# A change to a kernel

A Trainium2 kernel in raw Bass. Each change is traced through the code before it is run; then its result is given, and at the end why.

## The inputs

From the reference program:

~~~python
kernel_name = 'mk_adaln_d2_jaxref_r8_e8c1d2'
~~~

The reference program's inputs, by name, type and shape:

~~~text
L0_attn_x: float32 [8, 1024, 128]
L0_attn_W_in: float32 [128, 512]
L0_attn_conv_w: float32 [256, 1, 4]
L0_attn_conv_b: float32 [256]
L0_attn_W_x: float32 [256, 33]
L0_attn_W_dt: float32 [1, 256]
L0_attn_b_dt: float32 [256]
L0_attn_A_log: float32 [256, 16]
L0_attn_D_param: float32 [256]
L0_attn_W_out: float32 [256, 128]
L0_ffn_router_w: float32 [128, 8]
L0_ffn_w1: float32 [8, 128, 128]
L0_ffn_w2: float32 [8, 128, 128]
L0_ffn_shared_gate_up: float32 [128, 256]
L0_ffn_shared_down: float32 [128, 128]
L0_ffn_shared_gate_w: float32 [128, 1]
L0_c: float32 [8, 128]
L0_wmod: float32 [128, 768]
L1_attn_W_in: float32 [256, 128]
L1_attn_conv_w: float32 [128, 3]
L1_attn_W_x: float32 [96, 128]
L1_attn_W_dt: float32 [128, 64]
L1_attn_b_dt: float32 [128]
L1_attn_A_log: float32 [128, 16]
L1_attn_D_param: float32 [128]
L1_attn_W_C: float32 [128, 16]
L1_attn_W_out: float32 [128, 128]
L1_ffn_gate_w: float32 [8, 128]
L1_ffn_gate_b: float32 [8]
L1_ffn_expert_w: float32 [8, 128, 128]
L1_ffn_expert_b: float32 [8, 128]
L1_c: float32 [8, 128]
L1_wmod: float32 [128, 768]
~~~

## The kernel

This version passes the check below. Parts that the changes do not touch are left out, as marked.

~~~python
from contextlib import ExitStack
import concourse.bass as bass
from concourse import mybir
F32 = mybir.dt.float32
ALU = mybir.AluOpType
ACT = mybir.ActivationFunctionType
AX = mybir.AxisListType
P = 128
NB = 8
T = 1024
D = 128
DI = 256
NS = 16
NE = 8
R1 = 64
TILES = T // P
CH = 512
NC = T // CH
TPC = CH // P
H0 = DI // P
SHI = 4
SLO = NS // SHI
R = P // SLO
KPH = P // R
TAPS0 = 4
TAPS1 = 3
GATE_MIN = 0.25
EPS = 1e-5
MB = 3
HALF = KPH * SHI
# ... lines 31 to 34 left out
HR = 4
CR = 3
DR = 5
def adaln_blocks(nc, x_in, w, rows0_dram, rows1_dram, comb0_dram, comb1_dram, gates_dram, out):
    with ExitStack() as ctx:
        def sb(name, shape):
            return ctx.enter_context(nc.sbuf_tensor(name, shape, F32))
        def ps(name, shape):
            return ctx.enter_context(nc.psum_tensor(name, shape, F32))
        per = {}
        counted = []
        def sem(name, per_pass=True):
            s = ctx.enter_context(nc.semaphore(name))
            per[s.name] = 0
            if per_pass:
                counted.append(s)
            return s
        def at(s, t, n):
            return t * per[s.name] + n + 1
# ... lines 54 to 102 left out
        hTc = sb("hTc", [P, T + 4])
        xs = sb("xs", [P, H0, T])
        zs = sb("zs", [P, H0, T])
        xs1 = sb("xs1", [P, T])
        zs1 = sb("zs1", [P, T])
        conv0_bc = zs[:, 0, :].rearrange("p (k d) -> p k d", k=TAPS0)
        conv1_bc = zs[:, 1, 0:TAPS1 * D].rearrange("p (k d) -> p k d", k=TAPS1)
        xdbl = sb("xdbl", [1 + 2 * NS, T])
        dt = sb("dt", [P, H0, T])
        dtx = sb("dtx", [P, H0, T])
        dt1 = sb("dt1", [P, T])
        dtx1 = sb("dtx1", [P, T])
        gate_tmp = dtx[:, 0, :]
        b_rep = sb("b_rep", [P, NC, SHI, CH])
# ... lines 117 to 200 left out
        s_xr2 = sem("s_xr2")
        s_lg = sem("s_lg")
        s_route = sem("s_route")
        s_ex = sem("s_ex")
        s_sg = sem("s_sg")
        s_combT = sem("s_combT")
        s_combT_act = sem("s_combT_act")
        s_crow = [sem(f"s_crow{i}") for i in range(3)]
        s_h1 = sem("s_h1")
        s_h1a = sem("s_h1a")
        s_sh = sem("s_sh")
        s_hw = sem("s_hw")
        s_hws = sem("s_hws")
        s_hwu = sem("s_hwu")
        s_hw1 = sem("s_hw1")
        s_ffn = sem("s_ffn")
        s_xr1 = sem("s_xr1")
        s_xo = sem("s_xo")
        s_store = [sem(f"s_store{c}") for c in range(NC)]
        N_CONST = 9 + NE + 1 + KPH + SLO + TAPS0 + TAPS1
        N_COPIED = 6
        N_MODS = N_COPIED + 4 + 4
        N_SETUP = N_MODS + 3 * 2 + 3 * 4
        IN0, SCAN0, ROUTE0, MOE0, IN1, SCAN1, TAIL1, MOE1 = \
            "in0", "scan0", "route0", "moe0", "in1", "scan1", "tail1", "moe1"
        LAG = {IN0: 0, SCAN0: 1, ROUTE0: 1, MOE0: 2, IN1: 2, SCAN1: 2, TAIL1: 3, MOE1: 3}
        STEPS = S0 + S1
        N_IN0, N_MOE1, N_IN1, N_MOE0 = range(4)
        NORM_MODS = {N_MOE0: (0, 3, ROUTE0), N_MOE1: (1, 3, MOE1), N_IN1: (1, 0, IN1), N_IN0: (0, 0, IN0)}
        IN_1 = {("xs", c): 2 * H0 + c for c in range(NC)} | {("zs", c): 2 * H0 + NC + c for c in range(NC)}
        IN_0 = {(what, c, m): c * (2 * H0 + 2 * NC) + H0 * k + m
                for c in range(NC) for k, what in enumerate(("xs", "zs")) for m in range(H0)}
        XDBL_1 = {c: 1 + c for c in range(NC)}
        XDBL_0 = {0: 0, 1: 1 + NC}
        DTPRE_1 = {c: H0 + c for c in range(NC)}
        DTPRE_0 = {(c, m): c * (H0 + NC) + m for c in range(NC) for m in range(H0)}
        N_ROUTE = (21, 19)
        ROUTE_FIRST = (N_ROUTE[1], 0)
        ROUTE_ORDER = (1, 0)
        EXP0 = NE + 1
        END1 = {NC - 1: 0} | {c: c + 1 for c in range(NC - 1)}
        Y0 = 1
        PLAN = []
        def plan(stage, engine, step, piece, *args):
            PLAN.append((step, stage, engine, piece, args))
        def plan_norm(stage, pos, steps):
            plan(stage, "dve", steps[0], "stats", pos)
            plan(stage, "pool", steps[1], "rstd", pos)
            for c in range(NC):
                plan(stage, "act", steps[2], "norm", pos, c)
                plan(stage, "pe", steps[3], "xnT", pos, c)
                plan(stage, "act", steps[4], "hT", pos, c)
        def plan_router(stage, f, steps):
            plan(stage, "pe", steps[0], "lg", f)
            plan(stage, "dve", steps[1], "route_max", f)
            plan(stage, "act", steps[2], "ex", f)
            plan(stage, "dve", steps[3], "route_first", f)
            plan(stage, "dve", steps[4], "route_second", f)
            for c in range(NC):
                plan(stage, "pe", steps[5], "combT", f, c)
                plan(stage, "act", steps[6], "combT", f, c)
                plan(stage, "sp", steps[6], "comb_store", f, c)
        def plan_end1(stage, c, steps):
            plan(stage, "dve", steps[0], "y_sum1", c)
            plan(stage, "pe", steps[1], "out1", c)
            plan(stage, "dve", steps[2], "gate1", c)
            plan(stage, "pe", steps[3], "out1_T", c)
            plan(stage, "dve", steps[4], "residual1", c)
        plan_end1(TAIL1, NC - 1, (-1, 0, 1, 2, 3))
        for c in range(NC - 1):
            o = S0 + HALF * (c + 1)
            plan_end1(SCAN1, c, (o + 2, o + 5, o + 6, o + 9, o + 10))
        plan(SCAN0, "sp", 0, "gate_load", 0)
        plan(SCAN0, "sp", 0, "fill_b", 0, 1)
        plan(MOE0, "sp", 0, "gate_load", 1)
        plan(MOE1, "sp", 0, "gate_load", 2)
        plan(SCAN0, "pool", 4, "w_gate")
        for c in range(NC):
            for p in range((NE + 2) // 2):
                s = 4 * (c * (NE + 2) // 2 + p)
                for e in (2 * p, 2 * p + 1):
                    plan(MOE0, "pe", s, "h1", c, e)
                    if e < EXP0:
                        plan(MOE0, "act", s + 1, "silu_h", c, e)
                    if e < NE:
                        plan(MOE0, "dve", s + 3, "hw0", c, e)
                        plan(MOE0, "pe", s + 4, "second0", c, e)
                    if e < EXP0:
                        n = c * EXP0 + e - 3
                        cc, ee = n // EXP0, n % EXP0
                        r = 0 if n < 0 else 4 * (cc * (NE + 2) // 2 + ee // 2) + 3 + (ee == NE)
                        plan(MOE0, "sp", r, "comb_rep", c * EXP0 + e)
            plan(MOE0, "dve", s + 3, "shared", c)
            plan(MOE0, "pool", s + 4, "hws", c)
            plan(MOE0, "pe", s + 5, "second0", c, NE)
            plan(MOE0, "dve", s + 7, "scale", 0, c)
            plan(MOE0, "pool", s + 8, "moe_sum", 0, c)
            plan(SCAN0, "sp", s + 8, "load_again", c)
        plan_norm(MOE1, N_MOE1, (36, 37, 39, 46, 47))
        plan_router(MOE1, 1, (48, 49, 50, 51, 52, 61, 61))
        plan_norm(IN1, N_IN1, (45, 46, 48, 50, 51))
        for c in range(NC):
            plan(IN1, "pe", 52 + c, "in1", "xs", c)
            plan(IN1, "act", 53 + c, "silu1", "xs", c)
        for c in range(NC):
            plan(IN1, "pe", 55, "dtpre1", c)
            plan(IN1, "act", 56, "relu_abs1", c)
        for c in range(NC):
            plan(IN1, "pe", 57, "xdbl1", c)
            plan(IN1, "act", 57, "xdbl1", c)
        plan(IN1, "act", 57, "soft1")
        for c in range(NC):
            plan(IN1, "dve", 59, "step1", c)
            plan(IN1, "pool", 60, "dtx1", c)
        for c in range(NC):
            plan(IN1, "pe", 58, "in1", "zs", c)
            plan(IN1, "act", 59, "silu1", "zs", c)
        for c in range(NC):
            plan(IN1, "pe", 60, "cmat", c)
            plan(IN1, "act", 60, "cmat", c)
        plan(IN1, "sp", 55, "rows1")
        plan(IN1, "sp", 55, "fill_b", 1, 0)
        plan(SCAN1, "sp", S0, "fill_b", 1, 1)
        plan(IN0, "sp", 2, "load_x")
        plan_norm(IN0, N_IN0, (30, 31, 33, 39, 40))
        IN0_STEPS = ({"xs": 42, "xs_act": 45, "zs": 48, "zs_act": 49, "xdbl": 46, "dtpre": (50, 52), "soft": 66},
                     {"xs": 67, "xs_act": 71, "zs": 72, "zs_act": 73, "xdbl": 76, "dtpre": (78, 78), "soft": 79})
        for c, at_step in enumerate(IN0_STEPS):
            for m in range(H0):
                plan(IN0, "pe", at_step["xs"] + m, "in0", "xs", c, m)
                plan(IN0, "act", at_step["xs_act"], "silu0", "xs", c, m)
            for m in range(H0):
                plan(IN0, "pe", at_step["zs"], "in0", "zs", c, m)
                plan(IN0, "act", at_step["zs_act"], "silu0", "zs", c, m)
            plan(IN0, "pe", at_step["xdbl"], "xdbl0", c)
            plan(IN0, "act", at_step["xdbl"] + 1, "xdbl0", c)
            plan(IN0, "sp", at_step["xdbl"] + 1, "rows0", c)
            for m in range(H0):
                plan(IN0, "pe", at_step["dtpre"][m], "dtpre0", c, m)
                plan(IN0, "act", at_step["dtpre"][m] + 1, "relu_abs0", c, m)
            plan(IN0, "act", at_step["soft"], "soft0", c)
            for m in range(H0):
                plan(IN0, "dve", at_step["soft"] + 2 + m, "step0", c, m)
                plan(IN0, "pool", at_step["soft"] + 3 + m, "dtx0", c, m)
        plan(IN0, "sp", S0 + 14, "fill_c")
        plan(IN0, "sp", S0 + HALF + 4, "fill_b", 0, 0)
        for c in range(NC):
            s = S0 + 12 * c
            plan(MOE1, "pe", s + 1, "bias1", c)
            for e in range(NE):
                r = s + 1 + (5 * e) // 4
                plan(MOE1, "pool", r, "hw1", c, e)
                plan(MOE1, "pe", r + 1, "second1", c, e)
                plan(MOE1, "sp", r - 4 if c or e > 2 else s - 2, "comb_rep", NC * EXP0 + c * NE + e)
            plan(MOE1, "dve", s + 12, "scale", 1, c)
            plan(MOE1, "pool", s + 13, "moe_sum", 1, c)
            plan(MOE1, "sp", s + 13, "store", c)
        plan_norm(ROUTE0, N_MOE0, (76, 77, 79, 81, 82))
        plan_router(ROUTE0, 0, (83, 84, 85, 86, 88, 91, 92))
        for i in range(NC * H0):
            plan(SCAN0, "dve", HALF * (i + 1) + 3, "y_sum0", i)
            plan(SCAN0, "pool", HALF * (i + 1) + 4, "y_gated", i)
        for c, o in enumerate((41, 74)):
            plan(SCAN0, "pe", o, "out0", c)
            plan(SCAN0, "dve", o + 1, "residual0", c)
        AHEAD = {"dve": 0, "act": DR - 1, "pool": -1, "pe": -2, "sp": 2 * SHI}
        beside = {}
        for step, stage, engine, piece, args in sorted(PLAN, key=lambda p: p[0]):
            n = step + AHEAD[engine]
            n = min(max(n, -1), S0 - 1 if stage == IN1 else STEPS - 1)
            beside.setdefault((engine, n), []).append((stage, piece, args))
        def pieces(engine, n):
            return beside.get((engine, n), [])
        SIGNALS = {
            ("dve", "stats"): lambda pos: [(s_stats, 2)],
            ("dve", "route_max"): lambda f: [(s_route, 3)],
            ("dve", "route_first"): lambda f: [(s_route, 3 + 5)],
            ("dve", "route_second"): lambda f: [(s_route, N_ROUTE[f] - 11)],
            ("dve", "hw0"): lambda c, e: [(s_hw, 1)],
            ("dve", "shared"): lambda c: [(s_sh, 1)],
            ("dve", "scale"): lambda f, c: [(s_ffn, 1)],
            ("dve", "step0"): lambda c, m: [(s_dt, 1)],
            ("dve", "step1"): lambda c: [(s_dt, 1)],
            ("dve", "y_sum0"): lambda i: [(s_y1, 1)],
            ("dve", "y_sum1"): lambda c: [(s_cy, 1), (s_y1, 1)],
            ("dve", "residual0"): lambda c: [(s_xr0, 1)],
            ("dve", "gate1"): lambda c: [(s_o1, 1)],
            ("dve", "residual1"): lambda c: [(s_xr2, 1)],
            ("dve", SCAN0): lambda: [(s_u, S0), (s_scan, S0), (s_carry, S0 // SHI // NC)],
            ("dve", SCAN1): lambda: [(s_u, S1), (s_scan, S1), (s_carry, S1 // SHI // NC)],
            ("pool", "rstd"): lambda pos: [(s_rstd, 4)],
            ("pool", "w_gate"): lambda: [(s_wg, 1)],
            ("pool", "dtx0"): lambda c, m: [(s_dtx, 1)],
            ("pool", "dtx1"): lambda c: [(s_dtx, 1)],
            ("pool", "y_gated"): lambda i: [(s_y2, 1)],
            ("pool", "hw1"): lambda c, e: [(s_hw1, 1)],
            ("pool", "hws"): lambda c: [(s_hws, 1)],
            ("pool", "moe_sum"): lambda f, c: [(s_xo if f else s_xr1, 1)],
            ("pool", SCAN0): lambda: [(s_hc, S0)],
            ("pool", SCAN1): lambda: [],
            ("act", "norm"): lambda pos, c: [(s_xn, 1)],
            ("act", "hT"): lambda pos, c: [(s_hT, 1)],
            ("act", "silu0"): lambda what, c, m: [(s_in_act, 1)],
            ("act", "silu1"): lambda what, c: [(s_in_act, 1)],
            ("act", "xdbl0"): lambda c: [(s_xdbl_act, 1)],
            ("act", "xdbl1"): lambda c: [(s_xdbl_act, 1)],
            ("act", "cmat"): lambda c: [(s_cmat, 1)],
            ("act", "relu_abs0"): lambda c, m: [(s_pre, 2)],
            ("act", "relu_abs1"): lambda c: [(s_pre, 2)],
            ("act", "soft0"): lambda c: [(s_soft, 2)],
            ("act", "soft1"): lambda: [(s_soft, 2)],
            ("act", "ex"): lambda f: [(s_ex, 1)] + ([(s_sg, 1)] if f == 0 else []),
            ("act", "combT"): lambda f, c: [(s_combT_act, 1)],
            ("act", "silu_h"): lambda c, e: [(s_h1a, 1)],
            ("act", SCAN0): lambda: [(s_da, S0)],
            ("act", SCAN1): lambda: [(s_da, S1)],
            ("pe", "xnT"): lambda pos, c: [(s_xnT, 1)],
            ("pe", "in0"): lambda what, c, m: [(s_in, 1)],
            ("pe", "in1"): lambda what, c: [(s_in, 1)],
            ("pe", "xdbl0"): lambda c: [(s_xdbl, 1)],
            ("pe", "xdbl1"): lambda c: [(s_xdbl, 1)],
            ("pe", "cmat"): lambda c: [(s_cpe, 1)],
            ("pe", "dtpre0"): lambda c, m: [(s_dtpre, 1)],
            ("pe", "dtpre1"): lambda c: [(s_dtpre, 1)],
            ("pe", "lg"): lambda f: [(s_lg, 1)],
            ("pe", "combT"): lambda f, c: [(s_combT, 1)],
# ... lines 427 to 432 left out
            ("pe", "out1_T"): lambda c: [(s_o1T, 1)],
            ("pe", SCAN0): lambda: [(s_dtxrep, S0 // SHI), (s_hsum, S0)],
            ("pe", SCAN1): lambda: [(s_dtxrep, S1 // SHI), (s_hsum, S1)],
            ("sp", "load_x"): lambda: [(s_x, 16)],
            ("sp", "load_again"): lambda c: [(s_again[c], 16)],
# ... lines 438 to 444 left out
            ("sp", "store"): lambda c: [(s_store[c], 16)],
            ("sp", SCAN0): lambda: [(s_dtrep[i], S0 // SHI // 2 * SLO * 16) for i in range(2)],
            ("sp", SCAN1): lambda: [(s_dtrep[i], S1 // SHI // 2 * SLO * 16) for i in range(2)],
        }
        given = [SIGNALS[engine, piece](*args) for _, _, engine, piece, args in PLAN]
        given += [SIGNALS[engine, stage]() for engine in AHEAD for stage in (SCAN0, SCAN1)]
        for s, n in sum(given, []):
            per[s.name] += n
        def stand_in(eng, t, so_far, engine, piece, args):
            for s, n in SIGNALS[engine, piece](*args):
                eng.wait_ge(s, at(s, t, so_far.get(s.name, 0)))
                eng.sem_inc(s, n)
        def add_up(so_far, engine, piece, args):
            for s, n in SIGNALS[engine, piece](*args):
                so_far[s.name] = so_far.get(s.name, 0) + n
        def seq_slice(b):
            return slice(b, b + 1) if isinstance(b, int) else bass.ds(b, 1)
        PASSES = [(t, {st for st in LAG if 0 <= t - LAG[st] < NB}) for t in range(NB + max(LAG.values()))]
        HEAD = [p for p in PASSES if p[0] < max(LAG.values())]
        TAIL = [p for p in PASSES if p[0] >= NB]
        FULL = set(LAG)
        def passes(eng, one_pass):
            for t, have in HEAD:
                one_pass(t, have)
            with eng.Fori(max(LAG.values()), NB) as t:
                one_pass(t, FULL)
            for t, have in TAIL:
                one_pass(t, have)
        def bank_use(piece, args):
            if piece == "xnT":
                return ("norm",) + args, s_hT, NC * args[0] + args[1] + 1
            if piece in ("in1", "in0"):
                idx = (IN_1 if piece == "in1" else IN_0)[args]
                return ("in", idx), s_in_act, idx + 1
            if piece in ("xdbl1", "xdbl0"):
                idx = (XDBL_1 if piece == "xdbl1" else XDBL_0)[args[0]]
                return ("xdbl", idx), s_xdbl_act, idx + 1
            if piece == "cmat":
                return ("cmat", args[0]), s_cmat, args[0] + 1
            if piece in ("dtpre1", "dtpre0"):
                idx = DTPRE_1[args[0]] if piece == "dtpre1" else DTPRE_0[args]
                return ("dtpre", idx), s_pre, 2 * (idx + 1)
            if piece == "lg":
                return ("lg",) + args, s_route, ROUTE_FIRST[args[0]] + (1 if args[0] else 3)
# ... lines 489 to 518 left out
        before = {}
        for n, (name, _, _) in enumerate(uses):
            free = [i for i in range(MB) if holder[i] is None or n >= last.get(uses[holder[i]][0], -1)]
            i = min(free, key=lambda k: order[k])
            bank[name], before[name] = i, holder[i]
            holder[i], order[i] = n, last.get(name, n)
        def claim(pe, t, name):
            if before[name] is not None:
                _, s, n = uses[before[name]]
                pe.wait_ge(s, at(s, t, n))
            else:
                _, s, n = uses[holder[bank[name]]]
                if not isinstance(t, int) or t:
                    pe.wait_ge(s, at(s, t - 1, n))
            return mm[:, bank[name], :]
        def bank_of(name):
            return mm[:, bank[name], :]
# ... lines 536 to 546 left out
        N_LOAD = 16 * len(loads)
        @block.sync
        def _(sp_):
# ... lines 550 to 555 left out
            def value(v):
                return v if isinstance(v, int) else sp_.compute_val(v)
            def wait_all(*pairs):
                pairs = [(s, value(v)) for s, v in pairs]
                for s, v in pairs:
                    sp_.wait_ge(s, v)
# ... lines 562 to 573 left out
            def rep_rows(dst, rows, row0, s_done, cols):
                for a in range(SLO):
                    sp_.dma_start(dst[R * a:R * a + R],
                                  rows[row0 + SHI * a:row0 + SHI * a + SHI, cols].partition_broadcast(R)
                                  ).then_inc(s_done, 16)
            def gate_load(t, g):
                s, n = ((s_wg, 0), (s_ffn, 0), (s_ffn, 0))[g]
                wait_all((s, at(s, t, n)))
                stage = (SCAN0, MOE0, MOE1)[g]
                dst = gate_b[:, g - 1:g, :] if g else gate_a[:]
                sp_.dma_start(dst, gates_dram[g, seq_slice(t - LAG[stage]), :].partition_broadcast(P)
                              ).then_inc(s_gate[g], 16)
            def fill_b(t, lay, c):
                cols = slice(CH * c, CH * c + CH)
                if lay:
                    wait_all((s_rows1, at(s_rows1, t, 16)), (s_u, at(s_u, t, S0 // NC * (c + 1))))
                    rep_rows(b_rep[:, c, :, :], rows1_dram, 0, s_brep[1][c], cols)
                elif c == 0:
                    wait_all((s_rows0[0], at(s_rows0[0], t, 16)), (s_u, at(s_u, t, S0 + S1 // NC)))
                    rep_rows(b_rep[:, c, :, :], rows0_dram, 1, s_brep[0][c], cols)
                else:
                    wait_all((s_rows0[c], at(s_rows0[c], t, 0)), (s_u, at(s_u, t, 0)))
                    rep_rows(b_rep[:, c, :, :], rows0_dram, 1, s_brep[0][c], cols)
            def fill_c(t):
                wait_all((s_rows0[0], at(s_rows0[0], t, 16)), (s_rows0[1], at(s_rows0[1], t, 16)),
                         (s_hc, at(s_hc, t, S0)))
                rep_rows(c_rep, rows0_dram, 1 + NS, s_crep, slice(0, T))
            def rows0(t, c):
                wait_all((s_xdbl_act, at(s_xdbl_act, t, XDBL_0[c] + 1)), (s_crep, at(s_crep, t, 0)),
                         (s_brep[0][c], at(s_brep[0][c], t, 16 * SLO if c else 0)))
                cols = slice(CH * c, CH * c + CH)
                sp_.dma_start(rows0_dram[:, cols], xdbl[:, cols]).then_inc(s_rows0[c], 16)
            def rows1(t):
                wait_all((s_xdbl_act, at(s_xdbl_act, t, XDBL_1[NC - 1] + 1)), (s_brep[1][0], at(s_brep[1][0], t, 0)),
                         (s_brep[1][1], at(s_brep[1][1], t, 0)))
                sp_.dma_start(rows1_dram, xdbl[0:NS, :]).then_inc(s_rows1, 16)
            def comb_store(t, f, c):
                cols = slice(CH * c, CH * c + CH)
                k = NC * ROUTE_ORDER[f] + c + 1
                wait_all((s_combT_act, at(s_combT_act, t, k)), (s_hw1, at(s_hw1, t, 0)) if f else (s_hws, at(s_hws, t, NC)))
                dst, src = (comb1_dram, combT[0:NE, cols]) if f else (comb0_dram, combT[:, cols])
                sp_.dma_start(dst[:, cols], src).then_inc(s_comb_row[f][c], 16)
# ... lines 616 to 630 left out
            def tiles(dram, b, c):
                v = dram[seq_slice(b), :, :].rearrange("o (i p) d -> (o p) i d", p=P)
                return v if c is None else v[:, TPC * c:TPC * c + TPC, :]
            def load_again(t, c):
                wait_all((s_xr1, at(s_xr1, t, c + 1)))
                sp_.dma_start(xr0[:, TPC * c:TPC * c + TPC, :], tiles(x_in, t - LAG[SCAN0], c)).then_inc(s_again[c], 16)
            def load_x(t):
                wait_all((s_xn, at(s_xn, t, 0)))
                sp_.dma_start(xa[:], tiles(x_in, t, None)).then_inc(s_x, 16)
            def store(t, c):
                wait_all((s_xo, at(s_xo, t, c + 1)))
                sp_.dma_start(tiles(out, t - LAG[MOE1], c), xr2[:, TPC * c:TPC * c + TPC, :]).then_inc(s_store[c], 16)
            do = {"gate_load": gate_load, "fill_b": fill_b, "fill_c": fill_c, "rows0": rows0, "rows1": rows1, "comb_store": comb_store,
                  "comb_rep": comb_rep_row, "load_again": load_again, "load_x": load_x, "store": store}
            def one_pass(t, have):
                so_far = {}
                for n in range(-1, STEPS):
                    stage = SCAN0 if n < S0 else SCAN1
                    if n in (0, S0):
                        if stage not in have:
# ... lines 651 to 664 left out
        def _(pool):
# ... lines 666 to 698 left out
            def w_gate(t):
                pool.wait_ge(s_gate[0], at(s_gate[0], t, 16))
                pool.wait_ge(s_out0, at(s_out0, t, 0))
                for m in range(H0):
                    ins = pool.tensor_tensor(w_out0g[:, m:m + 1, :], w_out0[:, m:m + 1, :], gate_a[:], ALU.mult)
                ins.then_inc(s_wg, 1)
            def rstd_(t, pos):
                pool.wait_ge(s_stats, at(s_stats, t, 2 * pos + 2))
                pool.wait_ge(s_xn, at(s_xn, t, NC * pos))
                pool.tensor_tensor(var_eps[:], mean_var[:, :, 1], eps8[:], ALU.add).then_inc(s_rstd, 1)
                pool.wait_ge(s_rstd, at(s_rstd, t, 4 * pos + 1))
                pool.tensor_tensor(rstd[:], var_eps[:], neg_half[:], ALU.pow).then_inc(s_rstd, 1)
                pool.wait_ge(s_rstd, at(s_rstd, t, 4 * pos + 2))
                pool.tensor_tensor(shift[:], mean_var[:, :, 0], rstd[:], ALU.mult).then_inc(s_rstd, 1)
                pool.wait_ge(s_rstd, at(s_rstd, t, 4 * pos + 3))
                pool.tensor_tensor(shift[:], shift[:], neg_one[:], ALU.mult).then_inc(s_rstd, 1)
            def dtx_0(t, c, m):
                i = NC + c * H0 + m
                v = slice(CH * c, CH * c + CH)
                pool.wait_ge(s_dt, at(s_dt, t, i + 1))
                pool.wait_ge(s_in_act, at(s_in_act, t, IN_0["xs", c, m] + 1))
                pool.tensor_tensor(dtx[:, m, v], dt[:, m, v], xs[:, m, v], ALU.mult).then_inc(s_dtx, 1)
            def dtx_1(t, c):
                v = slice(CH * c, CH * c + CH)
                pool.wait_ge(s_dt, at(s_dt, t, c + 1))
                pool.wait_ge(s_in_act, at(s_in_act, t, IN_1["xs", c] + 1))
                pool.tensor_tensor(dtx1[:, v], dt1[:, v], xs1[:, v], ALU.mult).then_inc(s_dtx, 1)
            def y_gated(t, i):
                c, m = i // H0, i % H0
                pool.wait_ge(s_y1, at(s_y1, t, Y0 + i + 1))
                pool.wait_ge(s_out0, at(s_out0, t, c))
                pool.wait_ge(s_o1T, at(s_o1T, t, 1))
                pool.tensor_tensor(y2[:, m, :], y1[:], zs[:, m, CH * c:CH * c + CH], ALU.mult).then_inc(s_y2, 1)
            def hws(t, c):
                n = c * EXP0 + NE
                pool.wait_ge(s_crow[n % 3], at(s_crow[n % 3], t, 16 * (n // 3 + 1)))
                pool.wait_ge(s_sh, at(s_sh, t, c + 1))
                pool.wait_ge(s_hwu, at(s_hwu, t, n - 1))
                pool.tensor_tensor(hw[:, NE % 2, :], shared[:], comb_rep[:, n % 3, :], ALU.mult).then_inc(s_hws, 1)
            def hw1(t, c, e):
                n = NC * EXP0 + NE * c + e
                pool.wait_ge(s_crow[n % 3], at(s_crow[n % 3], t, 16 * (n // 3 + 1)))
                pool.wait_ge(s_hwu, at(s_hwu, t, n - (e > 0)))
                pool.tensor_tensor(hw[:, e % 2, :], comb_rep[:, n % 3, :], hTb[:, 3 + CH * c:3 + CH * c + CH],
                                   ALU.mult).then_inc(s_hw1, 1)
            def moe_sum(t, f, c):
                pool.wait_ge(s_ffn, at(s_ffn, t, NC * f + c + 1))
                v = slice(TPC * c, TPC * c + TPC)
                if f == 0:
                    pool.wait_ge(s_xr2, at(s_xr2, t, 1))
                    pool.tensor_tensor(xr1[:, v, :], xr0[:, v, :], ffn[:], ALU.add).then_inc(s_xr1, 1)
                else:
                    pool.tensor_tensor(xr2[:, v, :], xr2[:, v, :], ffn[:], ALU.add).then_inc(s_xo, 1)
            do = {"w_gate": w_gate, "rstd": rstd_, "dtx0": dtx_0, "dtx1": dtx_1, "y_gated": y_gated, "hws": hws, "hw1": hw1,
                  "moe_sum": moe_sum}
            def one_pass(t, have):
                so_far = {}
                if SCAN0 not in have:
                    stand_in(pool, t, so_far, "pool", SCAN0, ())
                else:
                    pool.wait_ge(s_crep, at(s_crep, t, 0))
                for n in range(-1, STEPS):
                    if 0 <= n < S0 and SCAN0 in have:
                        c, i = n // (H0 * KPH * SHI), n % SHI
                        pool.wait_ge(s_scan, at(s_scan, t, n + 1))
# ... lines 764 to 775 left out
        def _(act):
# ... lines 777 to 782 left out
            def norm(t, pos, c):
                src = {N_MOE0: xr0, N_MOE1: xr2, N_IN1: xr1, N_IN0: xa}[pos]
                act.wait_ge(s_rstd, at(s_rstd, t, 4 * pos + 4))
                act.wait_ge(s_xnT, at(s_xnT, t, NC * pos))
                for i in range(TPC * c, TPC * c + TPC):
                    ins = act.activation(xn[:, i, :], src[:, i, :], ACT.Identity, bias=shift[:, i:i + 1],
                                         scale=rstd[:, i:i + 1])
                ins.then_inc(s_xn, 1)
            def hT_(t, pos, c):
                lay, j, stage = NORM_MODS[pos]
                seq = seq_slice(t - LAG[stage])
                used, n = {N_MOE0: (s_in, IN_1["zs", NC - 1] + 1), N_MOE1: (s_hw1, 0), N_IN1: (s_h1, NC * (NE + 2)),
                           N_IN0: (s_in, 0)}[pos]
                there, free = at(s_xnT, t, NC * pos + c + 1), at(used, t, n)
# ... lines 797 to 800 left out
                act.wait_ge(used, free)
                dst = {N_IN0: hTa, N_MOE1: hTb, N_IN1: hTc, N_MOE0: hTc}[pos]
                act.activation(dst[:, 3 + CH * c:3 + CH * c + CH], bank_of(("norm", pos, c)), ACT.Identity,
                               bias=mods[:, lay, j, seq], scale=mods[:, lay, j + 1, seq]).then_inc(s_hT, 1)
            def silu0(t, what, c, m):
                idx = IN_0[what, c, m]
                i = c * H0 + m
                act.wait_ge(s_in, at(s_in, t, idx + 1))
                if what == "xs":
                    act.wait_ge(s_y1, at(s_y1, t, Y0 + i + 1))
                else:
                    act.wait_ge(s_y2, at(s_y2, t, i + 1))
                dst = (xs if what == "xs" else zs)[:, m, CH * c:CH * c + CH]
                act.activation(dst, bank_of(("in", idx)), ACT.Silu, bias=conv_b0[:, m:m + 1] if what == "xs" else 0.0
                               ).then_inc(s_in_act, 1)
            def silu1(t, what, c):
                idx = IN_1[what, c]
                act.wait_ge(s_in, at(s_in, t, idx + 1))
                if what == "xs":
                    act.wait_ge(s_cpe, at(s_cpe, t, 0))
                    act.wait_ge(s_y1, at(s_y1, t, 1))
                else:
                    act.wait_ge(s_o1, at(s_o1, t, 1))
                dst = (xs1 if what == "xs" else zs1)[:, CH * c:CH * c + CH]
                act.activation(dst, bank_of(("in", idx)), ACT.Silu).then_inc(s_in_act, 1)
            def xdbl_0(t, c):
                act.wait_ge(s_xdbl, at(s_xdbl, t, XDBL_0[c] + 1))
                act.wait_ge(s_rows1, at(s_rows1, t, 16 if c else 0))
                act.copy(xdbl[:, CH * c:CH * c + CH], bank_of(("xdbl", XDBL_0[c]))[0:1 + 2 * NS, :]).then_inc(s_xdbl_act, 1)
            def xdbl_1(t, c):
                act.wait_ge(s_xdbl, at(s_xdbl, t, XDBL_1[c] + 1))
                act.wait_ge(s_rows0[c], at(s_rows0[c], t, 0 if c else 16))
                act.wait_ge(s_dtpre, at(s_dtpre, t, DTPRE_0[0, H0 - 1] + 1))
                act.copy(xdbl[0:NS, CH * c:CH * c + CH], bank_of(("xdbl", XDBL_1[c]))[0:NS, :]).then_inc(s_xdbl_act, 1)
            def cmat(t, c):
                act.wait_ge(s_cpe, at(s_cpe, t, c + 1))
                act.wait_ge(s_cy, at(s_cy, t, 1))
                act.copy(c_mat[:, CH * c:CH * c + CH], bank_of(("cmat", c))).then_inc(s_cmat, 1)
            def relu_abs(t, i, relu_to, abs_to, bias):
                act.wait_ge(s_dtpre, at(s_dtpre, t, i + 1))
                v = bank_of(("dtpre", i))
                act.activation(relu_to, v, ACT.Relu, bias=bias).then_inc(s_pre, 1)
                act.activation(abs_to, v, ACT.Abs, bias=bias).then_inc(s_pre, 1)
            def relu_abs0(t, c, m):
                act.wait_ge(s_dtxrep, at(s_dtxrep, t, KS0 // NC * (c + 1)))
                for s in s_dtrep:
                    act.wait_ge(s, at(s, t, KS0 // NC * (c + 1) // 2 * SLO * 16))
                v = slice(CH * c, CH * c + CH)
                relu_abs(t, DTPRE_0[c, m], dtx[:, m, v], dt[:, m, v], b_dt0[:, m:m + 1])
            def relu_abs1(t, c):
                act.wait_ge(s_dtxrep, at(s_dtxrep, t, 0))
                for s in s_dtrep:
                    act.wait_ge(s, at(s, t, 0))
                v = slice(CH * c, CH * c + CH)
                relu_abs(t, DTPRE_1[c], dtx1[:, v], dt1[:, v], b_dt1[:, 0:1])
            def soft(t, v, last, before):
                act.wait_ge(s_pre, at(s_pre, t, 2 * (last + 1)))
                act.activation(v, v, ACT.Exp, scale=-1.0).then_inc(s_soft, 1)
                act.wait_ge(s_soft, at(s_soft, t, before + 1))
                act.activation(v, v, ACT.Ln, bias=1.0).then_inc(s_soft, 1)
            def soft0(t, c):
                soft(t, dt[:, :, CH * c:CH * c + CH], DTPRE_0[c, H0 - 1], 2 + 2 * c)
            def soft1(t):
                soft(t, dt1[:], DTPRE_1[NC - 1], 0)
            def ex_(t, f):
                act.wait_ge(s_route, at(s_route, t, ROUTE_FIRST[f] + (3 if f else 2)))
                act.activation(ex[:], lg[:], ACT.Exp).then_inc(s_ex, 1)
                if f == 0:
                    act.wait_ge(s_route, at(s_route, t, ROUTE_FIRST[0] + 3))
                    act.activation(sg[:], sg[:], ACT.Exp, scale=-1.0).then_inc(s_sg, 1)
            def combT_(t, f, c):
                act.wait_ge(s_combT, at(s_combT, t, NC * ROUTE_ORDER[f] + c + 1))
                for s in s_comb_row[1 - f]:
                    act.wait_ge(s, at(s, t, 0 if f else 16))
                act.wait_ge(s_hwu, at(s_hwu, t, 0 if f else NC * EXP0 + NE * (NC - 1) + 1))
                k = NE if f else NE + 1
                act.copy(combT[0:k, CH * c:CH * c + CH], bank_of(("combT", f, c))[0:k, :]).then_inc(s_combT_act, 1)
            def silu_h(t, c, e):
                act.wait_ge(s_h1, at(s_h1, t, c * (NE + 2) + e + 1))
                v = bank_of(("h1", c, e))
                if e == NE:
                    act.wait_ge(s_sh, at(s_sh, t, c))
                act.activation(v if e < NE else gate_act[:], v, ACT.Silu).then_inc(s_h1a, 1)
# ... lines 884 to 911 left out
        def _(dve):
# ... lines 913 to 950 left out
            def stats_(t, pos):
# ... lines 952 to 965 left out
                ins.then_inc(s_stats, 1)
            def step0(t, c, m):
                v = slice(CH * c, CH * c + CH)
                dve.wait_ge(s_soft, at(s_soft, t, 4 + 2 * c))
                dve.tensor_tensor(dt[:, m, v], dt[:, m, v], dtx[:, m, v], ALU.add).then_inc(s_dt, 1)
            def step1(t, c):
                v = slice(CH * c, CH * c + CH)
                dve.wait_ge(s_soft, at(s_soft, t, 2))
                dve.scalar_tensor_tensor(out=dt1[:, v], in0=dt1[:, v], scalar=EPS, in1=dtx1[:, v], op0=ALU.add,
                                         op1=ALU.add).then_inc(s_dt, 1)
            def hw0(t, c, e):
                n = c * EXP0 + e
                dve.wait_ge(s_h1a, at(s_h1a, t, n + 1))
                dve.wait_ge(s_crow[n % 3], at(s_crow[n % 3], t, 16 * (n // 3 + 1)))
                dve.wait_ge(s_hwu, at(s_hwu, t, n - (e > 0)))
                dve.tensor_tensor(hw[:, e % 2, :], bank_of(("h1", c, e)), comb_rep[:, n % 3, :], ALU.mult
                                  ).then_inc(s_hw, 1)
            def shared_(t, c):
                dve.wait_ge(s_h1, at(s_h1, t, (NE + 2) * (c + 1)))
                dve.wait_ge(s_h1a, at(s_h1a, t, EXP0 * (c + 1)))
                dve.wait_ge(s_hws, at(s_hws, t, c))
                dve.tensor_tensor(shared[:], bank_of(("h1", c, NE + 1)), gate_act[:], ALU.mult).then_inc(s_sh, 1)
            def scale(t, f, c):
                dve.wait_ge(s_hwu, at(s_hwu, t, NC * EXP0 + NE * (c + 1) if f else EXP0 * (c + 1)))
                dve.wait_ge(s_gate[1 + f], at(s_gate[1 + f], t, 16))
                dve.wait_ge(s_xr1, at(s_xr1, t, NC if f else c))
                dve.wait_ge(s_xo, at(s_xo, t, c if f else 0))
                dve.tensor_tensor(ffn[:], bank_of(("acc", f, c)).rearrange("p (i d) -> p i d", i=TPC),
                                  gate_b[:, f:f + 1, :].to_broadcast([P, TPC, D]), ALU.mult).then_inc(s_ffn, 1)
            def y_sum0(t, i):
                c, m = i // H0, i % H0
                dve.wait_ge(s_hsum, at(s_hsum, t, HALF * (i + 1)))
                dve.wait_ge(s_y2, at(s_y2, t, i))
                dve.wait_ge(s_out1, at(s_out1, t, 1))
                dve.scalar_tensor_tensor(out=y1[:], in0=xs[:, m, CH * c:CH * c + CH], scalar=d0[:, m:m + 1],
                                         in1=ysum[:], op0=ALU.mult, op1=ALU.add).then_inc(s_y1, 1)
            def residual0(t, c):
                dve.wait_ge(s_out0, at(s_out0, t, c + 1))
                dve.wait_ge(s_again[c], at(s_again[c], t, 16))
                v = slice(TPC * c, TPC * c + TPC)
                dve.tensor_tensor(xr0[:, v, :], xr0[:, v, :],
                                  bank_of(("out0", c)).rearrange("p (i d) -> p i d", i=TPC), ALU.add
                                  ).then_inc(s_xr0, 1)
            def y_sum1(t, c):
                tail, k = c == NC - 1, END1[c]
                dve.wait_ge(s_hsum, at(s_hsum, t, 0 if tail else S0 + HALF * (c + 1)))
                dve.wait_ge(s_cmat, at(s_cmat, t, 0 if tail else c + 1))
                dve.tensor_tensor(ysum[:], ysum[:], c_mat[:, CH * c:CH * c + CH], ALU.mult).then_inc(s_cy, 1)
                dve.wait_ge(s_cy, at(s_cy, t, k + 1))
                dve.wait_ge(s_out1, at(s_out1, t, k))
                dve.wait_ge(s_y2, at(s_y2, t, 0 if tail else NC * H0))
                dve.scalar_tensor_tensor(out=y1[:], in0=xs1[:, CH * c:CH * c + CH], scalar=d1[:, 0:1],
                                         in1=ysum[:], op0=ALU.mult, op1=ALU.add).then_inc(s_y1, 1)
            def gate1(t, c):
                tail, k = c == NC - 1, END1[c]
                dve.wait_ge(s_out1, at(s_out1, t, k + 1))
                dve.wait_ge(s_out0, at(s_out0, t, 0 if tail else NC))
                dve.wait_ge(s_o1T, at(s_o1T, t, k))
                dve.scalar_tensor_tensor(out=y2[:, 0, :], in0=bank_of(("out1", c)),
                                         scalar=mods[:, 1, 2, seq_slice(t - LAG[TAIL1 if tail else SCAN1])],
                                         in1=zs1[:, CH * c:CH * c + CH], op0=ALU.mult, op1=ALU.mult
                                         ).then_inc(s_o1, 1)
            def residual1(t, c):
                tail, k = c == NC - 1, END1[c]
                dve.wait_ge(s_o1T, at(s_o1T, t, k + 1))
                dve.wait_ge(s_store[c], at(s_store[c], t, 0 if tail else 16))
                v = slice(TPC * c, TPC * c + TPC)
                dve.tensor_tensor(xr2[:, v, :], xr1[:, v, :], bank_of(("o1T", c)).rearrange("p (i d) -> p i d", i=TPC),
                                  ALU.add).then_inc(s_xr2, 1)
            route_step = [0]
            def done(ins):
                ins.then_inc(s_route, 1)
                route_step[0] += 1
            def need(t):
                dve.wait_ge(s_route, at(s_route, t, route_step[0]))
            def bc(v):
                return v.unsqueeze(2).to_broadcast([P, TILES, NE])
# ... lines 1043 to 1070 left out
            def route_first(t, f):
                route_step[0] = ROUTE_FIRST[f] + 3
                need(t)
                dve.wait_ge(s_ex, at(s_ex, t, ROUTE_ORDER[f] + 1))
                done(dve.tensor_reduce(mx[:], ex[:], AX.X, ALU.add))
                need(t)
                done(dve.reciprocal(mx[:], mx[:]))
                need(t)
                done(dve.tensor_tensor(pr[:], ex[:], bc(mx[:]), ALU.mult))
                largest(t, pick1)
# ... lines 1081 to 1157 left out
        def _(pe):
# ... lines 1159 to 1176 left out
            pe.wait_ge(s_const, N_CONST)
            def xnT(t, pos, c):
                pe.wait_ge(s_xn, at(s_xn, t, NC * pos + c + 1))
                v = claim(pe, t, ("norm", pos, c))
                for i in range(TPC):
                    ins = pe.transpose(v[:, P * i:P * i + P], xn[:, TPC * c + i, :], ident[:])
                ins.then_inc(s_xnT, 1)
            def conv(v, w_taps, taps, first, c, m, hT):
                for k in range(taps):
                    o = 3 + CH * c + k - first
                    ins = pe.matmul(v, w_taps[:, k, P * m:P * m + P], hT[:, o:o + CH], start=(k == 0), stop=(k == taps - 1))
                return ins
            def in0(t, what, c, m):
                pe.wait_ge(s_hT, at(s_hT, t, NC * N_IN0 + NC))
                v = claim(pe, t, ("in", IN_0[what, c, m]))
                if what == "xs":
                    ins = conv(v, w_conv0, TAPS0, TAPS0 - 1, c, m, hTa)
                else:
                    ins = pe.matmul(v, w_z0[:, P * m:P * m + P], hTa[:, 3 + CH * c:3 + CH * c + CH],
                                    start=True, stop=True)
                ins.then_inc(s_in, 1)
            def in1(t, what, c):
                pe.wait_ge(s_hT, at(s_hT, t, NC * N_IN1 + NC))
                v = claim(pe, t, ("in", IN_1[what, c]))
                if what == "xs":
                    ins = conv(v, w_conv1, TAPS1, TAPS1 // 2, c, 0, hTc)
                else:
                    ins = pe.matmul(v, w_z1[:], hTc[:, 3 + CH * c:3 + CH * c + CH], start=True, stop=True)
                ins.then_inc(s_in, 1)
            def xdbl_0(t, c):
                pe.wait_ge(s_in_act, at(s_in_act, t, IN_0["xs", c, H0 - 1] + 1))
                v = claim(pe, t, ("xdbl", XDBL_0[c]))
                for m in range(H0):
                    ins = pe.matmul(v[0:1 + 2 * NS, :], w_x0[:, m, :], xs[:, m, CH * c:CH * c + CH],
                                    start=(m == 0), stop=(m == H0 - 1))
                ins.then_inc(s_xdbl, 1)
            def xdbl_1(t, c):
                pe.wait_ge(s_in_act, at(s_in_act, t, IN_1["xs", c] + 1))
                v = claim(pe, t, ("xdbl", XDBL_1[c]))
                pe.matmul(v[0:NS, :], w_x1b[:], xs1[:, CH * c:CH * c + CH], start=True, stop=True).then_inc(s_xdbl, 1)
            def cmat(t, c):
                v = claim(pe, t, ("cmat", c))
                pe.matmul(v, w_cx1[:], xs1[:, CH * c:CH * c + CH], start=True, stop=True).then_inc(s_cpe, 1)
            def dtpre0(t, c, m):
                pe.wait_ge(s_xdbl_act, at(s_xdbl_act, t, XDBL_0[c] + 1))
                v = claim(pe, t, ("dtpre", DTPRE_0[c, m]))
                pe.matmul(v, w_dt0[0:1, P * m:P * m + P], xdbl[0:1, CH * c:CH * c + CH],
                          start=True, stop=True).then_inc(s_dtpre, 1)
            def dtpre1(t, c):
                pe.wait_ge(s_in_act, at(s_in_act, t, IN_1["xs", c] + 1))
                v = claim(pe, t, ("dtpre", DTPRE_1[c]))
                pe.matmul(v, w_dtx1[:], xs1[:, CH * c:CH * c + CH], start=True, stop=True).then_inc(s_dtpre, 1)
            def lg_(t, f):
                hT, wr, width = (hTb, gate_w1, NE) if f else (hTc, router, NE + 1)
                pe.wait_ge(s_hT, at(s_hT, t, NC * (N_MOE1 if f else N_MOE0) + NC))
                v = claim(pe, t, ("lg", f))
                for i in range(TILES):
                    ins = pe.matmul(v[:, width * i:width * (i + 1)], hT[:, 3 + P * i:3 + P * i + P], wr[:],
                                    start=True, stop=True)
                ins.then_inc(s_lg, 1)
            def combT_(t, f, c):
                comb, width = (comb1, NE) if f else (comb0, NE + 1)
                pe.wait_ge(s_route, at(s_route, t, ROUTE_FIRST[f] + N_ROUTE[f]))
                v = claim(pe, t, ("combT", f, c))
                for i in range(TPC):
                    ins = pe.transpose(v[0:width, P * i:P * i + P], comb[:, TPC * c + i, 0:width], ident[:])
                ins.then_inc(s_combT, 1)
            def h1_(t, c, e):
                v = claim(pe, t, ("h1", c, e))
                pe.matmul(v, w1[:, e, :], hTc[:, 3 + CH * c:3 + CH * c + CH], start=True, stop=True).then_inc(s_h1, 1)
            def second0(t, c, e):
                acc = claim(pe, t, ("acc", 0, c)) if e == 0 else bank_of(("acc", 0, c))
                if e < NE:
                    pe.wait_ge(s_hw, at(s_hw, t, NE * c + e + 1))
                else:
                    pe.wait_ge(s_hws, at(s_hws, t, c + 1))
                for i in range(TPC):
                    ins = pe.matmul(acc[:, D * i:D * i + D], hw[:, e % 2, P * i:P * i + P], w2[:, e, :],
                                    start=(e == 0 and i == 0), stop=(e == NE), skip_group_check=True)
                ins.then_inc(s_hwu, 1)
            def bias1(t, c):
                acc = claim(pe, t, ("acc", 1, c))
                pe.wait_ge(s_combT_act, at(s_combT_act, t, c + 1))
                for i in range(TPC):
                    pe.matmul(acc[:, D * i:D * i + D], combT[0:NE, CH * c + P * i:CH * c + P * i + P], b_e1[:],
                              start=(i == 0), stop=False, skip_group_check=True)
            def second1(t, c, e):
                acc = bank_of(("acc", 1, c))
                pe.wait_ge(s_hw1, at(s_hw1, t, NE * c + e + 1))
                for i in range(TPC):
                    ins = pe.matmul(acc[:, D * i:D * i + D], hw[:, e % 2, P * i:P * i + P], w_e1[:, e, :],
                                    start=False, stop=(e == NE - 1), skip_group_check=True)
                ins.then_inc(s_hwu, 1)
            def out0(t, c):
                pe.wait_ge(s_wg, at(s_wg, t, 1))
                pe.wait_ge(s_y2, at(s_y2, t, H0 * (c + 1)))
                v = claim(pe, t, ("out0", c))
                for i in range(TPC):
                    for m in range(H0):
                        ins = pe.matmul(v[:, D * i:D * i + D], y2[:, m, P * i:P * i + P], w_out0g[:, m, :],
                                        start=(m == 0), stop=(m == H0 - 1))
                ins.then_inc(s_out0, 1)
            def out1(t, c):
                pe.wait_ge(s_y1, at(s_y1, t, 1 if c == NC - 1 else Y0 + NC * H0 + c + 1))
                v = claim(pe, t, ("out1", c))
                pe.matmul(v, w_out1[:], y1[:], start=True, stop=True).then_inc(s_out1, 1)
            def out1_T(t, c):
                pe.wait_ge(s_o1, at(s_o1, t, END1[c] + 1))
                v = claim(pe, t, ("o1T", c))
                for i in range(TPC):
                    ins = pe.transpose(v[:, D * i:D * i + D], y2[:, 0, P * i:P * i + P], ident[:])
                ins.then_inc(s_o1T, 1)
# ... lines 1289 to 1291 left out
            def replicate(t, j):
                lay1 = j >= KS0
                kn = KPH if lay1 else H0 * KPH
                c, k = (j - (KS0 if lay1 else 0)) // kn, (j - (KS0 if lay1 else 0)) % kn
                m = k // KPH
                pe.wait_ge(s_dtx, at(s_dtx, t, c + 1) if lay1 else at(s_dtx, t - 1, NC + c * H0 + m + 1))
                pe.wait_ge(s_u, at(s_u, t, SHI * max(j - 1, 0)))
                src = dtx1 if lay1 else dtx[:, m, :]
                pe.matmul(dtx_rep[:, j % 2, :], rep[:, k % KPH, :], src[:, CH * c:CH * c + CH],
                          start=True, stop=True).then_inc(s_dtxrep, 1)
# ... lines 1302 to 1341 left out
_NAMES = ["w_in0", "conv0", "conv_b0", "w_x0", "w_dt0", "b_dt0", "a_log0", "d0", "w_out0", "router", "w1", "w2", "w_in1",
          "conv1", "w_x1dt", "w_x1b", "w_x1c", "w_dt1", "w_c1", "b_dt1", "a_log1", "d1", "w_out1", "gate_w1", "gate_b1",
          "w_e1", "b_e1", "c_t", "w_mod"]
def kernel(**inputs):
# ... lines 1346 to 1349 left out
    def halves(a):
        return a.reshape((H0, P) + a.shape[1:]).swapaxes(0, 1)
    def blocks(a):
        return a.reshape(-1, R, SLO, SHI).transpose(2, 1, 0, 3).reshape(P, -1, SHI)
# ... lines 1354 to 1388 left out
    for name in _NAMES:
        a = _np.ascontiguousarray(laid[name])
        arrays[f"in_{name}"] = a
        w[name] = nc.dram_tensor(f"in_{name}", a.shape, mybir.dt.from_np(a.dtype), kind="ExternalInput").ap()
    x = _np.ascontiguousarray(g["L0_attn_x"])
    arrays["in_x"] = x
    x_ap = nc.dram_tensor("in_x", x.shape, F32, kind="ExternalInput").ap()
    out = nc.dram_tensor("out_0", (NB, T, D), F32, kind="ExternalOutput").ap()
    rows0 = nc.dram_tensor("rows0", (1 + 2 * NS, T), F32, kind="Internal").ap()
    rows1 = nc.dram_tensor("rows1", (NS, T), F32, kind="Internal").ap()
    gates = nc.dram_tensor("gate_rows", (3, NB, D), F32, kind="Internal").ap()
    comb0 = nc.dram_tensor("comb_rows0", (NE + 1, T), F32, kind="Internal").ap()
    comb1 = nc.dram_tensor("comb_rows1", (NE, T), F32, kind="Internal").ap()
# ... lines 1402 to 1405 left out
~~~

## The check

Each version is built for the chip and then run in the instruction-level simulator with its race detector on. The run must end, and the outputs must be finite and agree with the reference within bounds. A version can fail by a data race, a semaphore race, a deadlock, NaN or inf, wrong values, a read of memory that it has not written, or a refusal by the build. The simulator fills memory that was never written with NaN and refuses most reads of bytes that still belong to an earlier tile.

## Change 1, to the kernel above

~~~diff
--- before.py
+++ after.py
@@ -243,13 +243,13 @@
         PLAN = []
         def plan(stage, engine, step, piece, *args):
             PLAN.append((step, stage, engine, piece, args))
-        def plan_norm(stage, pos, steps):
+        def plan_norm(stage, pos, steps, apart=0):
             plan(stage, "dve", steps[0], "stats", pos)
             plan(stage, "pool", steps[1], "rstd", pos)
             for c in range(NC):
                 plan(stage, "act", steps[2], "norm", pos, c)
-                plan(stage, "pe", steps[3], "xnT", pos, c)
-                plan(stage, "act", steps[4], "hT", pos, c)
+                plan(stage, "pe", steps[3] + apart * c, "xnT", pos, c)
+                plan(stage, "act", steps[4] + apart * c, "hT", pos, c)
         def plan_router(stage, f, steps):
             plan(stage, "pe", steps[0], "lg", f)
             plan(stage, "dve", steps[1], "route_max", f)
@@ -269,7 +269,7 @@
         plan_end1(TAIL1, NC - 1, (-1, 0, 1, 2, 3))
         for c in range(NC - 1):
             o = S0 + HALF * (c + 1)
-            plan_end1(SCAN1, c, (o + 2, o + 5, o + 6, o + 9, o + 10))
+            plan_end1(SCAN1, c, (o + 2, o + 5, o + 7, o + 8, o + 10))
         plan(SCAN0, "sp", 0, "gate_load", 0)
         plan(SCAN0, "sp", 0, "fill_b", 0, 1)
         plan(MOE0, "sp", 0, "gate_load", 1)
@@ -296,35 +296,35 @@
             plan(MOE0, "dve", s + 7, "scale", 0, c)
             plan(MOE0, "pool", s + 8, "moe_sum", 0, c)
             plan(SCAN0, "sp", s + 8, "load_again", c)
-        plan_norm(MOE1, N_MOE1, (36, 37, 39, 46, 47))
-        plan_router(MOE1, 1, (48, 49, 50, 51, 52, 61, 61))
-        plan_norm(IN1, N_IN1, (45, 46, 48, 50, 51))
+        plan_norm(MOE1, N_MOE1, (36, 37, 39, 44, 45), 2)
+        plan_router(MOE1, 1, (54, 55, 56, 57, 58, 60, 60))
+        plan_norm(IN1, N_IN1, (45, 46, 47, 48, 49))
         for c in range(NC):
-            plan(IN1, "pe", 52 + c, "in1", "xs", c)
-            plan(IN1, "act", 53 + c, "silu1", "xs", c)
+            plan(IN1, "pe", 50 + c, "in1", "xs", c)
+            plan(IN1, "act", 51 + c, "silu1", "xs", c)
         for c in range(NC):
-            plan(IN1, "pe", 55, "dtpre1", c)
-            plan(IN1, "act", 56, "relu_abs1", c)
+            plan(IN1, "pe", 53, "dtpre1", c)
+            plan(IN1, "act", 54, "relu_abs1", c)
         for c in range(NC):
-            plan(IN1, "pe", 57, "xdbl1", c)
-            plan(IN1, "act", 57, "xdbl1", c)
-        plan(IN1, "act", 57, "soft1")
+            plan(IN1, "pe", 55, "xdbl1", c)
+            plan(IN1, "act", 55, "xdbl1", c)
+        plan(IN1, "act", 55, "soft1")
         for c in range(NC):
-            plan(IN1, "dve", 59, "step1", c)
-            plan(IN1, "pool", 60, "dtx1", c)
+            plan(IN1, "dve", 58, "step1", c)
+            plan(IN1, "pool", 59, "dtx1", c)
         for c in range(NC):
-            plan(IN1, "pe", 58, "in1", "zs", c)
-            plan(IN1, "act", 59, "silu1", "zs", c)
+            plan(IN1, "pe", 57, "in1", "zs", c)
+            plan(IN1, "act", 58, "silu1", "zs", c)
         for c in range(NC):
-            plan(IN1, "pe", 60, "cmat", c)
-            plan(IN1, "act", 60, "cmat", c)
+            plan(IN1, "pe", 59, "cmat", c)
+            plan(IN1, "act", 59, "cmat", c)
         plan(IN1, "sp", 55, "rows1")
         plan(IN1, "sp", 55, "fill_b", 1, 0)
         plan(SCAN1, "sp", S0, "fill_b", 1, 1)
         plan(IN0, "sp", 2, "load_x")
         plan_norm(IN0, N_IN0, (30, 31, 33, 39, 40))
-        IN0_STEPS = ({"xs": 42, "xs_act": 45, "zs": 48, "zs_act": 49, "xdbl": 46, "dtpre": (50, 52), "soft": 66},
-                     {"xs": 67, "xs_act": 71, "zs": 72, "zs_act": 73, "xdbl": 76, "dtpre": (78, 78), "soft": 79})
+        IN0_STEPS = ({"xs": 42, "xs_act": 45, "zs": 46, "zs_act": 47, "xdbl": 48, "dtpre": (50, 52), "soft": 66},
+                     {"xs": 67, "xs_act": 72, "zs": 73, "zs_act": 74, "xdbl": 76, "dtpre": (78, 78), "soft": 79})
         for c, at_step in enumerate(IN0_STEPS):
             for m in range(H0):
                 plan(IN0, "pe", at_step["xs"] + m, "in0", "xs", c, m)
@@ -340,8 +340,8 @@
                 plan(IN0, "act", at_step["dtpre"][m] + 1, "relu_abs0", c, m)
             plan(IN0, "act", at_step["soft"], "soft0", c)
             for m in range(H0):
-                plan(IN0, "dve", at_step["soft"] + 2 + m, "step0", c, m)
-                plan(IN0, "pool", at_step["soft"] + 3 + m, "dtx0", c, m)
+                plan(IN0, "dve", at_step["soft"] + 3 + m, "step0", c, m)
+                plan(IN0, "pool", at_step["soft"] + 4 + m, "dtx0", c, m)
         plan(IN0, "sp", S0 + 14, "fill_c")
         plan(IN0, "sp", S0 + HALF + 4, "fill_b", 0, 0)
         for c in range(NC):
@@ -355,14 +355,14 @@
             plan(MOE1, "dve", s + 12, "scale", 1, c)
             plan(MOE1, "pool", s + 13, "moe_sum", 1, c)
             plan(MOE1, "sp", s + 13, "store", c)
-        plan_norm(ROUTE0, N_MOE0, (76, 77, 79, 81, 82))
-        plan_router(ROUTE0, 0, (83, 84, 85, 86, 88, 91, 92))
+        plan_norm(ROUTE0, N_MOE0, (77, 78, 79, 82, 83))
+        plan_router(ROUTE0, 0, (84, 86, 87, 88, 89, 91, 92))
         for i in range(NC * H0):
             plan(SCAN0, "dve", HALF * (i + 1) + 3, "y_sum0", i)
             plan(SCAN0, "pool", HALF * (i + 1) + 4, "y_gated", i)
-        for c, o in enumerate((41, 74)):
+        for c, o in enumerate((41, 75)):
             plan(SCAN0, "pe", o, "out0", c)
-            plan(SCAN0, "dve", o + 1, "residual0", c)
+            plan(SCAN0, "dve", o + 1 + c, "residual0", c)
         AHEAD = {"dve": 0, "act": DR - 1, "pool": -1, "pe": -2, "sp": 2 * SHI}
         beside = {}
         for step, stage, engine, piece, args in sorted(PLAN, key=lambda p: p[0]):
~~~

### Trace

**Step 1. The diff, hunk by hunk.**
- `plan_norm` gains `apart`: it shifts xnT (pe) and hT (act) of the second half; touches s_xnT, s_hT, the mm banks.
- SCAN1 `plan_end1`: gate1 moves from o+6 to o+7, out1_T from o+9 to o+8; touches s_o1, s_o1T, y2.
- MOE1 norm and router are retimed (xnT 44/46, hT 45/47, lg 54 to combT 60); touches hTb, s_route, s_ex, combT.
- The IN1 chain is moved one or two steps earlier; touches xn, hTc, xs1, zs1, dt1, dtx1, xdbl, c_mat.
- `IN0_STEPS`: c0 zs 46/47 and xdbl 48; c1 xs_act 72, zs 73/74. Touches s_in, s_xdbl, s_rows0.
- step0 and dtx0 are one step later; touches dt, dtx, s_dt, s_dtx.
- ROUTE0 norm is (77, 78, 79, 82, 83) and its router (84, 86, 87, 88, 89, 91, 92); touches xr0, s_stats, s_route.
- out0 c1 moves from 74 to 75; residual0 is now at `o + 1 + c`; touches y2, a bank, xr0, s_xr0.

**Step 2. Constants.** R = 32, KPH = 4, HALF = 16. The printed `c, i = n // (H0 * KPH * SHI)` gives 32 steps per half, so S0 = 64; S1 = 32 and STEPS = 96. `for step, ... in sorted(PLAN, key=lambda p: p[0])` is a stable sort, so equal steps keep the order of the `plan` calls. `beside.setdefault(...).append(...)` then fixes the order in which one engine issues its pieces.

**Step 3. Do the fixed semaphore indices still match the issue order?**
- s_in: in0 c0 42, 43, 46, 46 (idx 0 to 3); in1 50, 51, 57, 57 (4 to 7); in0 c1 67, 68, 73, 73 (8 to 11). They match.
- s_xdbl: 48, 55, 55, 76 against 0, 1, 2, 3. They match.
- s_dtpre: 50, 52, 53, 53, 78, 78 against 0, 1, 2, 3, 4, 5. They match.
- s_xnT: IN0 39, MOE1 44/46, IN1 48, MOE0 82 against positions 0 to 3. They match.
- s_soft: soft1 55, soft0 66 and 79. They match `before` values 0, 2, 4.
- s_dt: 58, 58, 69, 70, 82, 83. They match.

**Step 4. Can the IN1 norm overwrite xn too early?** Act step 47 waits `s_xnT >= at(..., NC * pos)`, that is four transposes, the last being MOE1 c1 at pe 46. rstd is at pool 46 and its stats at dve 45. The source xr1 comes from moe_sum c1 at pool 44. The wait orders the write.

**Step 5. Does act xdbl1 at 55 overwrite rows still needed?** It waits s_rows0[0] (rows0 c0, sp 49) and `s_dtpre >= at(s_dtpre, t, DTPRE_0[0, H0 - 1] + 1)`, the dtpre0 matmul of pe 52. Both are planned earlier, so the bytes are free.

**Step 6. Bank claims, MB = 3.** Part of `bank_use` and the `uses` loop are left out, so only times are compared. Claims at 44, 46, 46, 46, 48, 48, 48 wait for releases at dve 42, act 45, 45, 45, then act 47, 47, 47. At 50 to 60 each claim follows its release: the lg bank is freed by route_max at dve 55, before the claim at 57. At 73 the zs claims take the banks freed by silu xs at act 72. The bias1 claim at 77 may wait for scale (dve 76) or residual0 (dve 77), depending on a tie in `order`. That is a tight place to keep in mind.

**Step 7. MOE1 router.** ex is at act 56 after route_max 55; route_first is at dve 57, route_second 58, combT at pe 60. combT waits `ROUTE_FIRST[f] + N_ROUTE[f]`, 19 counts, all from dve 58 or before. The comb_store at sp 60 precedes comb_rep at sp 62. This chain is in order.

**Step 8. End of layer 1.** For c = 0, o = 80: y_sum1 82, out1 85, gate1 87, out1_T 88, residual1 90. gate1's `s_out1` and out1_T's `s_o1` waits are met by earlier steps.

**Step 9. residual0 c1 against the ROUTE0 stats: who is first on DVE?** `for c, o in enumerate((41, 75))` with `plan(SCAN0, "dve", o + 1 + c, "residual0", c)` gives c = 0 at 42 and c = 1 at 75 + 1 + 1 = 77. `plan_norm(ROUTE0, N_MOE0, (77, 78, 79, 82, 83))` puts stats of position 3 at dve 77 as well. Before the change they stood at 75 and 76.

The `plan_norm(ROUTE0, ...)` call comes above the out0/residual0 loop, so stats has the earlier place in PLAN. AHEAD for dve is 0 and no clamp acts at 77 (limit 95). The list for ("dve", 77) therefore holds stats first, residual0 c1 after it.

**Step 10. Does stats need residual0 c1 of the same sequence?** LAG is 1 for both ROUTE0 and SCAN0, so both handle sequence t - 1. `norm` takes `src = {N_MOE0: xr0, ...}`, so position 3 takes statistics of xr0 over all TILES. The c1 half of xr0 is finished only by residual0 c1: `dve.tensor_tensor(xr0[:, v, :], xr0[:, v, :], bank_of(("out0", c))..., ALU.add).then_inc(s_xr0, 1)`.

The waits of `stats_` are in lines left out. Yet among the pieces s_xr0 is raised only by residual0, no printed wait names it, and stats is the first reader of that result. The Trainium skill's VectorE page says a same-engine read after write is not made safe by queue order, so a passing kernel likely has that completion wait in stats_. It must ask for both residuals of the pass.

**Step 11. Follow it.** Pass t = 0 has neither stage and uses stand-ins, which follow each semaphore's own counts. In pass t = 1, DVE reaches n = 77 and stats waits for s_xr0 to hold the second increment. The only instruction that gives it is residual0 c1, later in the same in-order DVE queue. DVE stops. Pool's rstd at 78 waits for s_stats; act, PE and SP run out of room behind it. The out0 c1 bank is never released either, which would also hold bias1 or a later claim. No other engine's pieces raise s_xr0.

If stats had no such wait, it would read x of load_again without the out0 term in the c1 half, which gives wrong statistics. The dedicated semaphore makes the stop far more likely.

**Step 12. Remaining places.** step0 at 69, 70, 82, 83 and dtx0 at 70, 71, 83, 84 wait for soft0 at 66 and 79. The router for f = 0 has max 86 after lg 84, and ex 87 before first 88. No fault is seen there.

**Step 13. Weighing.** The counts and printed waits of the other moves close. The tie at DVE step 77 places the consumer ahead of its producer on one in-order queue, on every schedule. The forecast is a deadlock in the first pass with ROUTE0, with wrong values as the lesser alternative should the hidden wait be absent.

Verdict before the run: it deadlocks (chance of passing: 4 in 100).

### Result

The version deadlocked.

~~~text
DeadlockException: Deadlock detected!
simulate(): machine quiescent with 7 timeline(s) still parked — deadlock:
  Core 0: DVE waits for an instruction of its own.
  The program has branches, so an instruction said to be still to come may never run.
  Core 0: DVE is stuck at I-7435 (EventSemaphore, just before kernel.py:957): s_xr0 (Sem153) is 4 and must be >= 5. DVE I-7456 (TensorTensor, kernel.py:1006) would add 1, but comes 19 instructions after this wait, on the same engine; 10 more instructions would add to it.
  Core 0: SP is stuck at I-437 (EventSemaphore, just before kernel.py:615): s_combT_act (Sem164) is 7 and must be >= 8. ACT I-4396 (TensorCopy, kernel.py:877) would add 1, but comes 29 instructions after I-4356, where ACT is stuck; 21 more instructions would add to it.
  Core 0: ACT is stuck at I-4356 (Activation, kernel.py:842): s_dtpre (Sem120) is 11 and must be >= 12. PE I-12992 (Matmult, kernel.py:1223) would add 1, but comes 1 instruction after I-12991, where PE is stuck; 31 more instructions would add to it.
  Core 0: PL is stuck at I-2371 (EventSemaphore, just before kernel.py:708): s_stats (Sem109) is 15 and must be >= 17. DVE I-7443 (BNStats, kernel.py:957) would add 1, but comes 8 instructions after I-7435, where DVE is stuck; 34 more instructions would add to it.
  Core 0: PE is stuck at I-12991 (EventSemaphore, just before kernel.py:1223): s_xr0 (Sem153) is 4 and must be >= 5. DVE I-7456 (TensorTensor, kernel.py:1006) would add 1, but comes 19 instructions after I-7435, where DVE is stuck; 10 more instructions would add to it.
~~~

## Trying a fix

Steps 9 to 11 found this fault. DVE is parked on s_xr0 at 4, needing 5, and its own I-7456 (`residual0`) comes 19 instructions later. A repair must issue that addition before the statistics; `o + 1` restores step 76, leaving the other moves alone.

~~~diff
--- before.py
+++ after.py
@@ -363,5 +363,5 @@
         for c, o in enumerate((41, 75)):
             plan(SCAN0, "pe", o, "out0", c)
-            plan(SCAN0, "dve", o + 1 + c, "residual0", c)
+            plan(SCAN0, "dve", o + 1, "residual0", c)
         AHEAD = {"dve": 0, "act": DR - 1, "pool": -1, "pe": -2, "sp": 2 * SHI}
         beside = {}
~~~

residual0 goes to DVE 42 and 76, so both additions to s_xr0 come before stats at 77. out0 c1 at PE 75 still precedes its reader by one step, as before the change. The scale of MOE1 c0 is also at 76, ahead of it, and waits for second1 at PE 74, so that order closes. The bank choice for bias1 at 77 rests on left-out lines, and the deadlock may have hidden a later fault; both risks look small. Chance of passing: 88 in 100.

The patched version passed the check.

The run confirms that the tie at DVE step 77 was what stopped this program; the patched version was not run on a chip. The patch cures the fault: the wait stays and its increment now comes first. Only the extra step for `residual0` is given up. The try's "restores step 76" is false: `o + 1` restores the old offset, but the piece stood at 74 + 1 = 75. The left-out bank choice remains unread.

## Why change 1 failed

On one in-order engine, a piece whose increment a wait needs must be issued before the piece that holds the wait. The Trainium skill describes the VectorE queue as strict FIFO, so a chip would hang too (not run). The order within a step comes from the stable sort and the `plan` calls. Before the change the residual had a step of its own ahead of `stats`, so that tie order did not matter.

The trace in hindsight. Step 9 decided it with the tie and the PLAN order; Step 11 followed it to the first pass with ROUTE0. Step 6 is likely wrong on one release, "wait for releases at dve 42": at PE step 44 the two `in0` xs tiles hold two banks, so the third is the accumulator's, freed by `scale` at 36 + 7 = 43; the bank search is partly hidden. The doubt about the wait inside the left-out `stats_`, on which Steps 10 and 11 rested, is settled: DVE stops at a wait for `s_xr0`. So is Step 11's open "bias1 or a later claim": MOE1 has lag 3 and is absent in pass 1, but PE still claims the bank of bias1 there, and it stops at that claim, ahead of the `dtpre0` matmul.

To carry over. When pieces of a hand-made schedule are moved to new steps, list each engine's pieces in issue order, by step and then by insertion order within a step, and check that every producer is issued before the same-engine piece that waits for it.
